# A change to a kernel

A Trainium2 kernel in raw Bass. Each change is traced through the code before it is run; then its result is given, and at the end why.

## The inputs

From the reference program:

~~~python
kernel_name = 'mk_hybrid_d1_jaxref_r8_7d6f32'
~~~

The reference program's inputs, by name, type and shape:

~~~text
L0_attn_a_x: float32 [8, 512, 128]
L0_attn_a_gamma: float32 [128]
L0_attn_a_beta: float32 [128]
L0_attn_a_W_in: float32 [128, 512]
L0_attn_a_W_conv: float32 [256, 4]
L0_attn_a_b_conv: float32 [256]
L0_attn_a_W_x: float32 [256, 40]
L0_attn_a_W_dt: float32 [8, 256]
L0_attn_a_b_dt: float32 [256]
L0_attn_a_A_log: float32 [256, 16]
L0_attn_a_Dskip: float32 [256]
L0_attn_a_W_out: float32 [256, 128]
L0_attn_b_W1: float32 [128, 512]
L0_attn_b_b1: float32 [512]
L0_attn_b_W2: float32 [128, 512]
L0_attn_b_b2: float32 [512]
L0_attn_b_Wz: float32 [512, 512]
L0_attn_b_bz: float32 [512]
L0_attn_b_Wh: float32 [512, 512]
L0_attn_b_bh: float32 [512]
L0_attn_b_Wo: float32 [512, 128]
L0_attn_b_bo: float32 [128]
L0_ffn_w_up: float32 [512, 128]
L0_ffn_w_down: float32 [128, 512]
~~~

## The kernel

This version passes the check below. Parts that the changes do not touch are left out, as marked.

~~~python
from contextlib import ExitStack
import concourse.bass as bass
from concourse import mybir
F32 = mybir.dt.float32
F32R = mybir.dt.float32r
ALU = mybir.AluOpType
ACT = mybir.ActivationFunctionType
AX_X = mybir.AxisListType.X
P = 128
ROWS, SEQ, D = 8, 512, 128
TILES = SEQ // P
INNER = 256
HALVES = INNER // P
STATE = 16
TAPS = 4
RANK = 8
FF = 512
FB = FF // P
LN_EPS = 1e-5
RMS_EPS = 1e-8
SCAN = 4
BACK = SCAN + STATE
SLOTS = BACK + 3
GATE_SLOTS, KEEP_SLOTS, NEW_SLOTS = (4, 6, 9, 14), (5, 7, 10, 15), (5, 7, 12, 16)
LAG = {"a": 1, "b": 2, "c": 3}
FIRST_FULL = 3
ROUNDS = ROWS + 3
BANKS = (["a.norm1", "c.up1", "c.up3", "a.up1", "a.up3", "b.h0", "b.h1", "a.sumsq", "a.down",
          "c.sumsq", "c.down", "a.norm2", "b.norm3", "a.in0", "a.in2", "a.in4", "a.in6"],
         ["c.up0", "c.up2", "a.up0", "a.up2", "b.z0", "b.z1", "b.z2", "b.h2", "b.z3", "b.h3",
          "b.out", "a.in1", "a.in3", "a.in5", "a.in7"])
WORK_BANK = {p: k for k in range(2) for p in BANKS[k]}
def mark(i, product):
    def there(r):
        return [p for p in BANKS[WORK_BANK[product]] if LAG[p[0]] <= r < LAG[p[0]] + ROWS]
# ... lines 36 to 38 left out
    before = sum(len(there(r)) for r in range(FIRST_FULL))
    return (i - FIRST_FULL) * len(every) + before + every.index(product) + 1
def build(nc, x, gamma, beta, W_in, W_conv, b_conv, W_x, W_dt, b_dt, A_log, Dskip, W_out,
          W1, b1, W2, b2, Wz, bz, Wh, bh, Wo, bo, w_up, w_down, out):
    ctx = ExitStack()
    with ctx:
        def sb(name, shape, dt=F32):
            return ctx.enter_context(nc.sbuf_tensor(name, shape, dt))
        def sem(name):
            return ctx.enter_context(nc.semaphore(name))
        def flat(a):
            return a.rearrange("p a b -> p (a b)")
# ... lines 51 to 57 left out
        b_conv_c, b_dt_c = sb("b_conv_c", [P, HALVES]), sb("b_dt_c", [P, HALVES])
# ... lines 59 to 69 left out
        b1_c, b2_c, bz_c, bh_c = (sb(n, [P, FB]) for n in ("b1_c", "b2_c", "bz_c", "bh_c"))
# ... lines 71 to 89 left out
        b_all = sb("b_all", [P, 2, SEQ])
        inflow = sb("inflow", [P, 2, HALVES, SEQ])
        state = sb("state", [P, 3, HALVES, SEQ])
        sp_relu = dtu
# ... lines 94 to 100 left out
        NORMS = (1, 2, 3)
# ... lines 102 to 111 left out
        act_b = sb("act_b", [P, FB, SEQ])
        square_c = sb("square_c", [P, FB, SEQ])
# ... lines 114 to 118 left out
        rms = {c: sb("rms_" + c, [P, TILES]) for c in "ac"}
        rden = {c: sb("rden_" + c, [P, TILES]) for c in "ac"}
        rscale = {c: sb("rscale_" + c, [P, TILES]) for c in "ac"}
        in_f = act_b
        in_hi, in_lo = sb("in_hi", [P, FB, SEQ], F32R), sb("in_lo", [P, FB, SEQ], F32R)
        skip_f = sb("skip_f", [P, FB, SEQ])
        gate = sb("gate", [P, 2, SEQ])
# ... lines 126 to 132 left out
        def pb(name, shape):
            return ctx.enter_context(nc.psum_tensor(name, shape, F32))
        dA = pb("dA", [P, HALVES, SEQ])
        b_ps, c_ps = pb("b_ps", [P, SEQ]), pb("c_ps", [P, SEQ])
# ... lines 137 to 157 left out
        s_xdbl, s_xdhi, s_xdlo = sem("xdbl_full"), sem("xd_hi_ready"), sem("xd_lo_ready")
        s_dtp, s_sparg, s_spexp, s_spln = (sem("dt_full"), sem("softplus_args"), sem("softplus_exp"),
                                           sem("softplus_ln"))
        s_dt, s_dtu, s_zero = sem("dt_ready"), sem("dtu_ready"), sem("zero_ready")
        s_bps, s_cps, s_ball = sem("b_full"), sem("c_full"), sem("b_copied")
        s_dA, s_inflow, s_scan, s_read, s_acc = (sem("decay_ready"), sem("inflow_ready"), sem("scan_done"),
                                                 sem("read_ready"), sem("acc_done"))
# ... lines 165 to 174 left out
        s_inlo, s_keep, s_gate1, s_hid, s_mixed, s_x2b = (sem("in_lo_ready"), sem("keep_ready"), sem("gate1_ready"),
                                                          sem("hid_ready"), sem("mixed_ready"), sem("x2b_ready"))
        def wait(eng, s, value):
            if not (isinstance(value, int) and value == 0):
                eng.wait_ge(s, value)
        def full(eng, i, p):
            wait(eng, s_full[WORK_BANK[p]], mark(i, p))
        def evacuated(eng, i, p):
            wait(eng, s_evac[WORK_BANK[p]], mark(i, p))
        def bank_free(eng, i, p):
            wait(eng, s_evac[WORK_BANK[p]], mark(i, p) - 1)
        def work_of(p):
            return work[WORK_BANK[p]]
        def made(p):
            return s_full[WORK_BANK[p]], 1
        def emptied(p):
            return s_evac[WORK_BANK[p]], 1
        def cols(j):
            return slice(j * P, (j + 1) * P)
        def rounds(eng, pre, mix, a, b, c, extra=None):
            def one(i, parts):
                for s in range(SLOTS):
                    if "p" in parts:
                        pre(i + 1, s)
                    if "m" in parts:
                        mix(i, s)
                    if "a" in parts:
                        a(i, i - 1, s)
                    if "c" in parts:
                        c(i, i - 3, s)
                    if "b" in parts:
                        b(i, i - 2, s)
                    if extra is not None and isinstance(i, int) and i >= 0:
                        extra(i, s)
            one(-1, "p")
            one(0, "pm")
            one(1, "pma")
            one(2, "pmab")
            with eng.Fori(FIRST_FULL, ROWS - 1) as i:
                one(i, "pmabc")
            one(ROWS - 1, "mabc")
            one(ROWS, "abc")
            one(ROWS + 1, "bc")
            one(ROWS + 2, "c")
        block = ctx.enter_context(nc.Block())
        W_MIX, W_TAIL = 16 * (9 + 2 + 4), 16 * (9 + TILES)
# ... lines 221 to 227 left out
            def store(i, t):
                evacuated(sp, i, "c.down")
                sp.dma_start(out[bass.ds(t, 1), :, :].rearrange("a (j p) d -> (a p) j d", p=P), out_tok[:, :, :]
                             ).then_inc(s_out, 16)
# ... lines 232 to 272 left out
        def _(pool):
# ... lines 274 to 309 left out
            def mix_inflow(b, n):
                pool.wait_ge(s_ball, STATE * b + n + 1)
                pool.wait_ge(s_scan, STATE * b + n - 1)
                pool.tensor_tensor(inflow[:, n % 2, :, :], dtu[:, :, :],
                                   b_all[:, n % 2, :].unsqueeze(1).broadcast_to([P, HALVES, SEQ]), ALU.mult
                                   ).then_inc(s_inflow, 1)
            def pre(b, s):
                if s == 16:
                    mix_root(b)
                if s == 20:
                    mix_h_lo(b)
            def mix(b, s):
                n = s - SCAN
                if s == 1:
                    mix_base(b)
                if 1 <= n < STATE - 1:
                    mix_inflow(b, n + 1)
            def norm_root(t, m):
                pool.wait_ge(s_vv[m], t + 1)
                pool.tensor_tensor(flat(root[m][:, :, :]), flat(vv[m][:, :, :]),
                                   (minus_half if m == 2 else plus_half)[:, :], ALU.pow).then_inc(s_root[m], 1)
            def ffn_sumsq(t, c):
                sq = square[c]
                pool.wait_ge(s_sq[c], FB * t + 4)
                pool.tensor_tensor(sq[:, 0:2, :], sq[:, 0:2, :], sq[:, 2:4, :], ALU.add).then_inc(s_sq2[c], 1)
                pool.wait_ge(s_sq2[c], t + 1)
                pool.tensor_tensor(sq_sum[c], sq[:, 0, :], sq[:, 1, :], ALU.add).then_inc(s_sqsum[c], 1)
            def ffn_rms(i, c):
                evacuated(pool, i, c + ".sumsq")
                pool.tensor_tensor(rms[c][:, :], ms[c][:, :], plus_half[:, 0:TILES], ALU.pow).then_inc(s_rms[c], 1)
            def gru_in_lo(i, j):
                evacuated(pool, i, "a.in%d" % j)
                pool.tensor_tensor(in_lo[:, j, :], in_f[:, j, :], in_hi[:, j, :].bitcast(F32), ALU.subtract
                                   ).then_inc(s_inlo, 1)
            def gru_keep(t, j):
                pool.wait_ge(s_gate1, FB * t + j + 1)
                if j >= 2:
                    pool.wait_ge(s_hid, FB * t + j - 1)
                pool.sem_inc(s_passed)
                pool.tensor_scalar(keep[:, j % 2, :], gate[:, j % 2, :], -0.5, 1.0, ALU.mult, ALU.add
                                   ).then_inc(s_keep, 1)
            def x2b(i, t):
                evacuated(pool, i, "a.down")
                if not isinstance(i, int) or i >= LAG["b"]:
                    evacuated(pool, i, "b.out")
                pool.tensor_tensor(x2b_tok[:, :, :], x2_tok[:, :, :], bo_tok[:, :, :], ALU.add).then_inc(s_x2b, 1)
            def a(i, t, s):
                if s == 0:
                    norm_root(t, 1)
                if s == 6:
                    ffn_sumsq(t, "a")
                if s == 9:
                    ffn_rms(i, "a")
                if s == 12:
                    norm_root(t, 2)
                if s == 19:
                    x2b(i, t)
                if s == 22:
                    for j in range(FB):
                        gru_in_lo(i, j)
            def b(i, t, s):
                if s in KEEP_SLOTS:
                    gru_keep(t, KEEP_SLOTS.index(s))
                if s == 18:
                    norm_root(t, 3)
            def c(i, t, s):
                if s == 8:
                    ffn_sumsq(t, "c")
                if s == 13:
                    ffn_rms(i, "c")
# ... lines 380 to 383 left out
        def _(act):
            def prepare(i, s):
                if (i, s) == (0, SCAN + 1):
                    act.wait_ge(s_w_tail, W_TAIL)
# ... lines 388 to 397 left out
            def mix_h(b):
                act.wait_ge(s_ht, b + 1)
                act.activation(h_f, b_ps[:, :], ACT.Identity, bias=beta_c[:, 0:1], scale=gamma_c[:, 0:1])
                act.activation(h_hi[:, :], b_ps[:, :], ACT.Identity, bias=beta_c[:, 0:1], scale=gamma_c[:, 0:1]
                               ).then_inc(s_hhi, 1)
            def mix_z(b, i):
                act.wait_ge(s_z, 2 * b + 2 - i)
                act.activation(flat(z_tok[:, 2 * i:2 * i + 2, :]), y_ps[i][:, :], ACT.Silu).then_inc(s_ztok, 1)
            def mix_u(b, h):
                act.wait_ge(s_conv, HALVES * TAPS * b + HALVES * (TAPS - 1) + h + 1)
                act.activation(u[:, h, :], conv[:, h, :], ACT.Silu).then_inc(s_u, 1)
            def mix_xd(b):
                act.wait_ge(s_xdbl, b + 1)
                act.activation(xd[:, :], b_ps[:, :], ACT.Copy).then_inc(s_xdhi, 1)
            def mix_softplus(b):
                for h in range(HALVES):
                    act.wait_ge(s_dtp, HALVES * b + h + 1)
                    act.activation(sp_relu[:, h, :], dA[:, h, :], ACT.Relu, bias=b_dt_c[:, h:h + 1])
                    act.activation(sp_abs[:, h, :], dA[:, h, :], ACT.Abs, bias=b_dt_c[:, h:h + 1]
                                   ).then_inc(s_sparg, 1)
                act.wait_ge(s_sparg, HALVES * b + HALVES)
                act.activation(sp_abs, sp_abs, ACT.Exp, scale=-1.0).then_inc(s_spexp, 1)
                act.wait_ge(s_spexp, b + 1)
                act.activation(sp_abs, sp_abs, ACT.Ln, bias=1.0).then_inc(s_spln, 1)
            def mix_b(b, n):
                act.wait_ge(s_bps, STATE * b + n + 1)
                if n >= 2:
                    act.wait_ge(s_inflow, STATE * b + n - 1)
                act.activation(b_all[:, n % 2, :], b_ps[:, :], ACT.Copy).then_inc(s_ball, 1)
            def mix_decay(b, n):
                if n == 0:
                    act.wait_ge(s_dt, b + 1)
                    act.wait_ge(s_zero, b + 1)
                else:
                    act.wait_ge(s_scan, STATE * b + n)
                act.activation(dA[:, 0, :], dt[:, 0, :], ACT.Exp, scale=decay_c[:, 0, n:n + 1])
                act.activation(dA[:, 1, 1:SEQ], dt[:, 1, 1:SEQ], ACT.Exp, scale=decay_c[:, 1, n:n + 1]
                               ).then_inc(s_dA, 1)
            def mix_gated(b, h):
                act.wait_ge(s_gt, HALVES * b + h + 1)
                act.activation(gated[:, h, :], (b_ps, c_ps)[h][:, :], ACT.Copy).then_inc(s_gated, 1)
            def pre(b, s):
                if s == 19:
                    mix_h(b)
            def mix(b, s):
                n = s - SCAN
                if s == 0:
                    mix_u(b, 0)
                    mix_u(b, 1)
                    mix_z(b, 1)
                    mix_z(b, 0)
                if s == 1:
                    mix_xd(b)
                if s == 3:
                    mix_softplus(b)
                    mix_b(b, 0)
                    mix_b(b, 1)
                    mix_decay(b, 0)
                if 0 <= n < STATE - 1:
                    mix_decay(b, n + 1)
                if 0 <= n < STATE - 2:
                    mix_b(b, n + 2)
                if s == BACK + 1:
                    mix_gated(b, 0)
                    mix_gated(b, 1)
            def norm_hi(i, m):
                p = {1: "a.norm1", 2: "a.norm2", 3: "b.norm3"}[m]
                full(act, i, p)
                act.activation(n_hi[m][:, :], work_of(p)[:, :], ACT.Copy).then_inc(s_nhi[m], 1)
            def ffn_gelu(i, c, j):
                p = c + ".up%d" % j
                full(act, i, p)
                act.activation(gelu[c][:, j, :], work_of(p)[:, :], ACT.Gelu).then_inc(*emptied(p))
            def ffn_square(i, c, j):
                evacuated(act, i, c + ".up%d" % j)
                act.activation(square[c][:, j, :], gelu[c][:, j, :], ACT.Square).then_inc(s_sq[c], 1)
            def gru_in(i, j):
                p = "a.in%d" % j
                full(act, i, p)
                if j < FB:
                    act.activation(in_f[:, j, :], work_of(p)[:, :], ACT.Silu, bias=b1_c[:, j:j + 1])
                    act.activation(in_hi[:, j, :], work_of(p)[:, :], ACT.Silu, bias=b1_c[:, j:j + 1]
                                   ).then_inc(*emptied(p))
                else:
                    act.activation(skip_f[:, j - FB, :], work_of(p)[:, :], ACT.Silu, bias=b2_c[:, j - FB:j - FB + 1]
                                   ).then_inc(*emptied(p))
            def gru_gate(i, t, j):
                p = "b.z%d" % j
                full(act, i, p)
                if j >= 2:
                    evacuated(act, i, "b.h%d" % (j - 2))
                    act.wait_ge(s_keep, FB * t + j - 1)
                act.activation(gate[:, j % 2, :], work_of(p)[:, :], ACT.Tanh, scale=0.5, bias=bzh_c[:, j:j + 1]
                               ).then_inc(*emptied(p))
                evacuated(act, i, p)
                act.activation(gate[:, j % 2, :], gate[:, j % 2, :], ACT.Copy, bias=1.0).then_inc(s_gate1, 1)
            def a(i, t, s):
                if s == 1:
                    norm_hi(i, 1)
                if s == 2:
                    for j in range(FB):
                        ffn_gelu(i, "a", j)
                if s in (4, 5):
                    ffn_square(i, "a", 2 * s - 8)
                    ffn_square(i, "a", 2 * s - 7)
                if s == 16:
                    norm_hi(i, 2)
                if s in (21, 22):
                    for j in range(4 * (s - 21), 4 * (s - 21) + 4):
                        gru_in(i, j)
            def b(i, t, s):
                if s in GATE_SLOTS:
                    gru_gate(i, t, GATE_SLOTS.index(s))
                if s == 19:
                    norm_hi(i, 3)
            def c(i, t, s):
                if s == 1:
                    act.wait_ge(s_inlo, FB * (min(t + 2, ROWS) if isinstance(t, int) else t + 2))
                    for j in range(FB):
                        ffn_gelu(i, "c", j)
                if s in (6, 7):
                    ffn_square(i, "c", 2 * s - 12)
                    ffn_square(i, "c", 2 * s - 11)
# ... lines 521 to 524 left out
        def _(dve):
# ... lines 526 to 585 left out
            def mix_conv(b):
                if not (isinstance(b, int) and b == 0):
                    dve.wait_ge(s_acc, STATE * b - 1)
                for s in range(TAPS):
                    for h in range(HALVES):
                        w = taps_c[:, h, TAPS - 1 - s:TAPS - s]
                        if s == 0:
                            dve.wait_ge(s_xi, HALVES * b + h + 1)
                            dve.tensor_scalar(conv[:, h, :], dA[:, h, :], w, b_conv_c[:, h:h + 1], ALU.mult, ALU.add
                                              ).then_inc(s_conv, 1)
                        else:
                            dve.wait_ge(s_conv, HALVES * TAPS * b + HALVES * (s - 1) + h + 1)
                            dve.scalar_tensor_tensor(conv[:, h, s:SEQ], dA[:, h, 0:SEQ - s], w, conv[:, h, s:SEQ],
                                                     ALU.mult, ALU.add).then_inc(s_conv, 1)
            def mix_skip(b):
                dve.wait_ge(s_u, HALVES * b + HALVES)
                for h in range(HALVES):
                    last = dve.tensor_scalar(skip_u[:, h, :], u[:, h, :], skip_c[:, h:h + 1], None, ALU.mult)
                last.then_inc(s_skip, 1)
            def mix_xd_lo(b):
                dve.wait_ge(s_xdhi, b + 1)
                for q in (32, 96):
                    last = dve.tensor_tensor(xd[q:q + 32, :], b_ps[q:q + 32, :], xd[q:q + 32, :].bitcast(F32),
                                             ALU.subtract)
                last.then_inc(s_xdlo, 1)
            def mix_zero(b):
                dve.wait_ge(s_sparg, HALVES * b + HALVES)
                dve.tensor_scalar(dA[:, 1, 0:1], ones[:, 0:1], 0.0, None, ALU.mult).then_inc(s_zero, 1)
            def mix_dt(b):
                dve.wait_ge(s_spln, b + 1)
                wait(dve, s_dA, STATE * b)
                dve.tensor_tensor(dt[:, :, :], sp_relu[:, :, :], sp_abs, ALU.add).then_inc(s_dt, 1)
                dve.wait_ge(s_dt, b + 1)
                dve.tensor_tensor(dtu[:, :, :], dt[:, :, :], u[:, :, :], ALU.mult).then_inc(s_dtu, 1)
            def mix_inflow(b, n):
                dve.wait_ge(s_dtu, b + 1)
                dve.wait_ge(s_ball, STATE * b + n + 1)
                if n == 0:
                    wait(dve, s_mix, b)
                else:
                    dve.wait_ge(s_y0, b + 1)
                dve.tensor_tensor(inflow[:, n, :, :], dtu[:, :, :],
                                  b_all[:, n, :].unsqueeze(1).broadcast_to([P, HALVES, SEQ]), ALU.mult
                                  ).then_inc(s_inflow, 1)
            def mix_scan(b, n):
                dve.wait_ge(s_dA, STATE * b + n + 1)
                dve.wait_ge(s_inflow, STATE * b + n + 1)
                if n >= 3:
                    dve.wait_ge(s_acc, STATE * b + n - 2)
                dve.tensor_tensor_scan(flat(state[:, n % 3, :, :]), flat(dA[:, :, :]), flat(inflow[:, n % 2, :, :]),
                                       0.0, ALU.mult, ALU.add).then_inc(s_scan, 1)
            def mix_read(b, n):
                dve.wait_ge(s_scan, STATE * b + n + 1)
                dve.wait_ge(s_cps, STATE * b + n + 1)
                dve.tensor_tensor(state[:, n % 3, :, :], state[:, n % 3, :, :],
                                  c_ps[:, :].unsqueeze(1).broadcast_to([P, HALVES, SEQ]), ALU.mult
                                  ).then_inc(s_read, 1)
            def mix_gate(b):
                dve.wait_ge(s_acc, STATE * b + STATE)
                dve.wait_ge(s_ztok, 2 * b + 2)
                for i in range(2):
                    at = flat(z_tok[:, 2 * i:2 * i + 2, :])
                    dve.tensor_tensor(at, y_ps[i][:, :], at, ALU.mult).then_inc(s_gtok, 1)
            def mix_x1(b):
                dve.wait_ge(s_mix, b + 1)
                dve.wait_ge(s_base, b + 1)
                dve.tensor_tensor(flat(x1_tok[:, :, :]), y_ps[0][:, :], flat(base_tok[:, :, :]), ALU.add
                                  ).then_inc(s_x1, 1)
            def pre(b, s):
                if s == 16:
                    mix_norm(b)
                if s == 17:
                    mix_apply(b)
                if s == BACK + 1:
                    mix_conv(b)
            def mix(b, s):
                n = s - SCAN
                if s == 1:
                    mix_xd_lo(b)
                    mix_skip(b)
                if s == 3:
                    mix_zero(b)
                    mix_dt(b)
                    mix_inflow(b, 0)
                    mix_inflow(b, 1)
                if 0 <= n < STATE:
                    mix_scan(b, n)
                if 1 <= n <= STATE:
                    mix_read(b, n - 1)
                if s == BACK:
                    mix_gate(b)
                if s == BACK + 2:
                    mix_x1(b)
            def norm_stats(t, m, src):
                for j in range(TILES):
                    last = dve.bn_stats(stat[m][:, j, :], src[:, j, :])
                last.then_inc(s_stat[m], 1)
                dve.wait_ge(s_stat[m], t + 1)
                dve.sem_inc(s_passed)
                for j in range(TILES):
                    last = dve.bn_aggr(mv[m][:, j, :], stat[m][:, j, :])
                last.then_inc(s_mv[m], 1)
                dve.wait_ge(s_mv[m], t + 1)
                for k, eps in enumerate((LN_EPS, LN_EPS) if m == 2 else (0.0, LN_EPS)):
                    last = dve.tensor_scalar(vv[m][:, k, :], mv[m][:, :, 1], eps, None, ALU.add)
                last.then_inc(s_vv[m], 1)
            def norm_apply(t, m, src):
                dve.wait_ge(s_root[m], t + 1)
                by = root[m][:, 0, :]
                if m != 2:
                    dve.scalar_tensor_tensor(den[m][:, :], root[m][:, 1, :], RMS_EPS, root[m][:, 0, :],
                                             ALU.mult, ALU.add).then_inc(s_den[m], 1)
                    dve.wait_ge(s_den[m], t + 1)
                    dve.reciprocal(scale[m][:, :], den[m][:, :]).then_inc(s_scale[m], 1)
                    dve.wait_ge(s_scale[m], t + 1)
                    by = scale[m]
                for j in range(TILES):
                    last = dve.tensor_scalar(n_tok[:, j, :], src[:, j, :], mv[m][:, j, 0:1], by[:, j:j + 1],
                                             ALU.subtract, ALU.mult)
                last.then_inc(s_ntok[m], 1)
            def norm_lo(i, t, m):
                p = {1: "a.norm1", 2: "a.norm2", 3: "b.norm3"}[m]
                dve.wait_ge(s_nhi[m], t + 1)
                dve.tensor_tensor(n_lo[m][:, :], work_of(p)[:, :], n_hi[m][:, :].bitcast(F32), ALU.subtract
                                  ).then_inc(*emptied(p))
# ... lines 711 to 715 left out
            def ffn_out(i, t, c, src, dst):
                p = c + ".down"
                dve.wait_ge(s_rms[c], t + 1)
                dve.tensor_scalar(rden[c][:, :], rms[c][:, :], RMS_EPS, None, ALU.add).then_inc(s_rden[c], 1)
                dve.wait_ge(s_rden[c], t + 1)
                dve.reciprocal(rscale[c][:, :], rden[c][:, :]).then_inc(s_rscale[c], 1)
# ... lines 722 to 724 left out
                    last = dve.scalar_tensor_tensor(dst[:, j, :], work_of(p)[:, cols(j)], rscale[c][:, j:j + 1],
                                                    src[:, j, :], ALU.mult, ALU.add)
                last.then_inc(*emptied(p))
            def gru_new(i, t, j):
                p = "b.h%d" % j
                full(dve, i, p)
                dve.wait_ge(s_gate1, FB * t + j + 1)
                dve.scalar_tensor_tensor(mixed[:, j, :], work_of(p)[:, :], bh_c[:, j:j + 1], gate[:, j % 2, :],
                                         ALU.add, ALU.mult).then_inc(*emptied(p))
            def gru_scan(i, t, j):
                evacuated(dve, i, "b.h%d" % j)
                dve.wait_ge(s_keep, FB * t + j + 1)
                dve.tensor_tensor_scan(mixed[:, j, :], keep[:, j % 2, :], mixed[:, j, :], 0.0,
                                       ALU.mult, ALU.add).then_inc(s_hid, 1)
            def gru_mixed(t, j):
                dve.wait_ge(s_hid, FB * t + j + 1)
                dve.scalar_tensor_tensor(mixed[:, j, :], mixed[:, j, :], 0.5, skip_f[:, j, :], ALU.mult, ALU.add
                                         ).then_inc(s_mixed, 1)
            def gru_out(i, t):
                full(dve, i, "b.out")
                dve.wait_ge(s_x2b, t + 1)
                dve.wait_ge(s_out, 16 * t + 16)
                dve.tensor_tensor(flat(x3_tok[:, :, :]), work_of("b.out")[:, :], flat(x2b_tok[:, :, :]), ALU.add
                                  ).then_inc(*emptied("b.out"))
            def a(i, t, s):
                if s == 0:
                    dve.wait_ge(s_x1, t + 1)
                    norm_stats(t, 1, x1_tok)
                    norm_apply(t, 1, x1_tok)
                if s == 1:
                    norm_lo(i, t, 1)
                if s == 8:
                    ffn_ms(i, "a")
                if s == 11:
                    ffn_out(i, t, "a", x1_tok, x2_tok)
                    evacuated(dve, i, "a.down")
                    norm_stats(t, 2, x2_tok)
                if s == 13:
                    norm_apply(t, 2, x2_tok)
                if s == 17:
                    norm_lo(i, t, 2)
            def b(i, t, s):
                if s in NEW_SLOTS:
                    j = NEW_SLOTS.index(s)
                    gru_new(i, t, j)
                    gru_scan(i, t, j)
                    gru_mixed(t, j)
                if s == 18:
                    gru_out(i, t)
                    evacuated(dve, i, "b.out")
                    norm_stats(t, 3, x3_tok)
                if s == 19:
                    norm_apply(t, 3, x3_tok)
                if s == 20:
                    norm_lo(i, t, 3)
            def c(i, t, s):
                if s == 12:
                    ffn_ms(i, "c")
                if s == 15:
                    ffn_out(i, t, "c", x3_tok, out_tok)
# ... lines 785 to 788 left out
        def _(pe):
            def three(dst, w_hi, w_lo, r_hi, r_lo, start=True, stop=True):
                pe.matmul(dst, w_hi, r_hi, start=start, stop=False)
                pe.matmul(dst, w_lo, r_hi, start=False, stop=False)
                return pe.matmul(dst, w_hi, r_lo, start=False, stop=stop)
            def prepare(i, s):
                if (i, s) == (0, SCAN + 3):
                    pe.wait_ge(s_abs, 2)
# ... lines 797 to 817 left out
            def mix_in(b):
                pe.wait_ge(s_hhi, b + 1)
                pe.wait_ge(s_hlo, b + 1)
                wait(pe, s_scan, STATE * b)
                for h in range(HALVES):
                    three(dA[:, h, :], win_hi[:, cols(h)], win_lo[:, cols(h)], h_hi[:, :], h_lo[:, :]
                          ).then_inc(s_xi, 1)
            def mix_zin(b, i):
                if i == 1:
                    wait(pe, s_gtok, 2 * b)
                else:
                    wait(pe, s_x1, b)
                for j in (2 * i, 2 * i + 1):
                    at = slice((j % 2) * INNER, (j % 2 + 1) * INNER)
                    last = three(y_ps[i][:, at], h_hi[:, cols(j)], h_lo[:, cols(j)],
                                 win_hi[:, INNER:2 * INNER], win_lo[:, INNER:2 * INNER])
                last.then_inc(s_z, 1)
            def mix_xdbl(b):
                pe.wait_ge(s_u, HALVES * b + HALVES)
                for h in range(HALVES):
                    last = pe.matmul(b_ps[:, :], wx_rep[:, h, :], u[:, h, :], start=(h == 0), stop=(h == HALVES - 1))
                last.then_inc(s_xdbl, 1)
            def mix_dtp(b):
                pe.wait_ge(s_xdlo, b + 1)
                for h in range(HALVES):
                    pe.matmul(dA[:, h, :], wdt_hi[:, cols(h)], xd[:, :], start=True, stop=False)
                    pe.matmul(dA[:, h, :], wdt_lo[:, cols(h)], xd[:, :], start=False, stop=True).then_inc(s_dtp, 1)
            def y_region(j, h):
                at = (j % 2) * INNER + h * P
                return y_ps[j // 2][:, at:at + P]
            def mix_skip(b):
                pe.wait_ge(s_skip, b + 1)
                pe.wait_ge(s_ztok, 2 * b + 2)
                for j in range(TILES):
                    for h in range(HALVES):
                        last = pe.matmul(y_region(j, h), skip_u[:, h, cols(j)], ident[:, :], is_transpose=True,
                                         start=(j % 2 == 0 and h == 0), stop=False, skip_group_check=True)
                last.then_inc(s_y0, 1)
            def mix_bn(b, n):
                if n:
                    pe.wait_ge(s_ball, STATE * b + n)
                pe.matmul(b_ps[:, :], pick[:, n:n + 1].broadcast_to([P, P]), xd[:, :], start=True, stop=True).then_inc(s_bps, 1)
            def mix_cn(b, n):
                if n:
                    pe.wait_ge(s_read, STATE * b + n)
                pe.matmul(c_ps[:, :], pick[:, STATE + n:STATE + n + 1].broadcast_to([P, P]), xd[:, :], start=True, stop=True).then_inc(s_cps, 1)
            def mix_acc(b, n):
                pe.wait_ge(s_read, STATE * b + n + 1)
                for h in range(HALVES):
                    for j in range(TILES):
                        last = pe.matmul(y_region(j, h), state[:, n % 3, h, cols(j)], ident[:, :], is_transpose=True,
                                         start=False, stop=(n == STATE - 1), skip_group_check=True)
                last.then_inc(s_acc, 1)
            def mix_gt(b):
                pe.wait_ge(s_gtok, 2 * b + 2)
                if isinstance(b, int) and b == ROWS - 1:
                    pe.wait_ge(s_ball, STATE * b + STATE)
                else:
                    pe.wait_ge(s_hhi, b + 2)
                for h in range(HALVES):
                    for j in range(TILES):
                        last = pe.transpose((b_ps, c_ps)[h][:, cols(j)], gated_tok[:, j, cols(h)], ident[:, :])
                    last.then_inc(s_gt, 1)
            def mix_out(b):
                pe.wait_ge(s_gated, HALVES * b + HALVES)
                for j in range(TILES):
                    for h in range(HALVES):
                        last = pe.matmul(y_ps[0][:, cols(j)], gated[:, h, cols(j)], wout_sb[:, h, :],
                                         start=(h == 0), stop=(h == HALVES - 1))
                last.then_inc(s_mix, 1)
            def pre(b, s):
                if s == 19:
                    mix_ht(b)
                if s == BACK:
                    mix_in(b)
                if s == BACK + 2:
                    mix_zin(b, 1)
            def mix(b, s):
                n = s - SCAN
                if s == 0:
                    mix_zin(b, 0)
                if s == 1:
                    mix_xdbl(b)
                if s == 2:
                    mix_dtp(b)
                if s == 3:
                    mix_bn(b, 0)
                    mix_skip(b)
                    mix_bn(b, 1)
                    mix_cn(b, 0)
                if 0 <= n < STATE - 2:
                    mix_bn(b, n + 2)
                if 1 <= n <= STATE:
                    if n < STATE:
                        mix_cn(b, n)
                    mix_acc(b, n - 1)
                if s == BACK + 1:
                    mix_gt(b)
                if s == BACK + 2:
                    mix_out(b)
            def norm_t(i, t, m):
                p = {1: "a.norm1", 2: "a.norm2", 3: "b.norm3"}[m]
                pe.wait_ge(s_ntok[m], t + 1)
                bank_free(pe, i, p)
                for j in range(TILES):
                    last = pe.transpose(work_of(p)[:, cols(j)], n_tok[:, j, :], ident[:, :])
                last.then_inc(*made(p))
            def ffn_up(i, c, j):
                p = c + ".up%d" % j
                m = {"a": 1, "c": 3}[c]
                if j == 0:
                    if c == "a":
                        evacuated(pe, i, "a.norm1")
                    else:
                        evacuated(pe, i - 1, "b.norm3")
                bank_free(pe, i, p)
                pe.matmul(work_of(p)[:, :], up_t[:, cols(j)], n_hi[m][:, :], start=True, stop=False)
                pe.matmul(work_of(p)[:, :], up_t[:, cols(j)], n_lo[m][:, :], start=False, stop=True
                          ).then_inc(*made(p))
            def ffn_down(i, c, part):
                p = c + ".down"
                if part == 0:
                    evacuated(pe, i, c + ".up2")
                    evacuated(pe, i, c + ".up3")
                    bank_free(pe, i, p)
                for k in range(FB):
                    last = pe.matmul(work_of(p)[:, cols(part)], gelu[c][:, k, cols(part)], down_t[:, k, :],
                                     start=(k == 0), stop=(k == FB - 1))
                if part == TILES - 1:
                    last.then_inc(*made(p))
            def ffn_sumsq(i, t, c):
                p = c + ".sumsq"
                pe.wait_ge(s_sqsum[c], t + 1)
                bank_free(pe, i, p)
                for j in range(TILES):
                    last = pe.matmul(work_of(p)[:, j:j + 1], sq_sum[c][:, cols(j)], ones[:, 0:1],
                                     start=True, stop=True)
                last.then_inc(*made(p))
            def gru_in(i, j):
                p = "a.in%d" % j
                if j == 0:
                    evacuated(pe, i, "a.norm2")
                bank_free(pe, i, p)
                three(work_of(p)[:, :], w12_hi[:, cols(j)], w12_lo[:, cols(j)], n_hi[2][:, :], n_lo[2][:, :]
                      ).then_inc(*made(p))
            def gru_gate(i, t, which, j, k):
                p = "b.%s%d" % (which, j)
                if p == "b.z0":
                    pe.wait_ge(s_inlo, FB * t + k + 1)
                if k == 0:
                    bank_free(pe, i, p)
                at = (which == "h") * FF + j * P
                last = three(work_of(p)[:, :], wzh_hi[:, k, at:at + P], wzh_lo[:, k, at:at + P],
                             in_hi[:, k, :], in_lo[:, k, :], start=(k == 0), stop=(k == FB - 1))
                if k == FB - 1:
                    last.then_inc(*made(p))
            def gru_out(i, t, part):
                p = "b.out"
                if part == 0:
                    pe.wait_ge(s_mixed, FB * t + FB)
                    bank_free(pe, i, p)
                for k in range(FB):
                    last = pe.matmul(work_of(p)[:, cols(part)], mixed[:, k, cols(part)], wo_sb[:, k, :],
                                     start=(k == 0), stop=(k == FB - 1))
                if part == TILES - 1:
                    last.then_inc(*made(p))
            GATES_AT = {3: ("z", 0, (0, 1, 2, 3)), 4: ("h", 0, (0, 1, 2, 3)), 5: ("z", 1, (0, 1, 2, 3)),
                        6: ("h", 1, (0, 1, 2, 3)), 7: ("z", 2, (0, 1)), 8: ("z", 2, (2, 3)),
                        10: ("h", 2, (0, 1)), 11: ("h", 2, (2, 3)), 13: ("z", 3, (0, 1, 2, 3)),
                        15: ("h", 3, (0, 1, 2, 3))}
            def a(i, t, s):
                if s == 1:
                    norm_t(i, t, 1)
                if s == 2:
                    for j in range(FB):
                        ffn_up(i, "a", j)
                if s == 8:
                    ffn_sumsq(i, t, "a")
                if s in (9, 10):
                    ffn_down(i, "a", 2 * (s - 9))
                    ffn_down(i, "a", 2 * (s - 9) + 1)
                if s == 16:
                    norm_t(i, t, 2)
                if s in (21, 22):
                    for j in range(4 * (s - 21), 4 * (s - 21) + 4):
                        gru_in(i, j)
            def b(i, t, s):
                if s in GATES_AT:
                    which, j, blocks = GATES_AT[s]
                    for k in blocks:
                        gru_gate(i, t, which, j, k)
                if s == 17:
                    for part in range(TILES):
                        gru_out(i, t, part)
                if s == 19:
                    norm_t(i, t, 3)
            def c(i, t, s):
                if s == 1:
                    for j in range(FB):
                        ffn_up(i, "c", j)
                if s == 11:
                    ffn_sumsq(i, t, "c")
                if s in (12, 14):
                    ffn_down(i, "c", s - 12)
                    ffn_down(i, "c", s - 11)
# ... lines 1023 to 1025 left out
            pe.wait_ge(s_wdt, 1)
            pe.wait_ge(s_pick, 1)
            pe.wait_ge(s_A, 1)
            rounds(pe, pre, mix, a, b, c, prepare)
_INS = ["x", "gamma", "beta", "W_in", "W_conv", "b_conv", "W_x", "W_dt", "b_dt", "A_log", "Dskip", "W_out",
        "W1", "b1", "W2", "b2", "Wz", "bz", "Wh", "bh", "Wo", "bo", "w_up", "w_down"]
def kernel(**inputs):
    import numpy as np
    import concourse.bacc as bacc
    from concourse import mybir
    from concourse.bass_utils import run_bass_kernel_spmd
    nc = bacc.Bacc("TRN2", target_bir_lowering=False, num_devices=1)
    short = {}
    for name, a in inputs.items():
        for prefix in ("L0_attn_a_", "L0_attn_b_", "L0_ffn_"):
            if name.startswith(prefix):
                short[name[len(prefix):]] = np.ascontiguousarray(a)
    arrays, args = {}, []
    for name in _INS:
        a = short[name]
        arrays[f"in_{name}"] = a
        args.append(nc.dram_tensor(f"in_{name}", a.shape, mybir.dt.from_np(a.dtype), kind="ExternalInput").ap())
    x = short["x"]
    args.append(nc.dram_tensor("out_x", x.shape, mybir.dt.from_np(x.dtype), kind="ExternalOutput").ap())
    build(nc, *args)
    r = run_bass_kernel_spmd(nc, [arrays], core_ids=[0])
    return r.results[0]["out_x"]
~~~

## The check

Each version is built for the chip and then run in the instruction-level simulator with its race detector on. The run must end, and the outputs must be finite and agree with the reference within bounds. A version can fail by a data race, a semaphore race, a deadlock, NaN or inf, wrong values, a read of memory that it has not written, or a refusal by the build. The simulator fills memory that was never written with NaN and refuses most reads of bytes that still belong to an earlier tile. The race detector takes semaphore waits and drains, with what follows from them, as order. Queue order serves between TensorE's matmuls and transposes, except in the row-tile case below; on another engine it does not order a compute instruction's write after an earlier compute instruction's read, whatever the distance. It also counts as data races, when nothing orders them, two engines on one PSUM bank and 32-partition quadrant, reads included; two matmuls from different row tiles of one tiling mode into one bank and quadrant; and two Pool instructions in which different Q7 cores both read or both write the same 16 partitions, the cores being counted from each operand's start partition. A wait on an engine's compute instruction covers its earlier compute instructions. Most reads of SBUF or PSUM bytes last written under another tensor's name are refused, padding included.

## Change 1, to the kernel above

~~~diff
--- before.py
+++ after.py
@@ -20,13 +20,13 @@
 RMS_EPS = 1e-8
 SCAN = 4
 BACK = SCAN + STATE
-SLOTS = BACK + 3
+SLOTS = BACK + 4
 GATE_SLOTS, KEEP_SLOTS, NEW_SLOTS = (4, 6, 9, 14), (5, 7, 10, 15), (5, 7, 12, 16)
 LAG = {"a": 1, "b": 2, "c": 3}
 FIRST_FULL = 3
 ROUNDS = ROWS + 3
-BANKS = (["a.norm1", "c.up1", "c.up3", "a.up1", "a.up3", "b.h0", "b.h1", "a.sumsq", "a.down",
-          "c.sumsq", "c.down", "a.norm2", "b.norm3", "a.in0", "a.in2", "a.in4", "a.in6"],
+BANKS = (["c.up1", "a.norm1", "c.up3", "a.up1", "a.up3", "b.h0", "b.h1", "a.sumsq", "a.down",
+          "c.sumsq", "c.down", "a.norm2", "a.in0", "a.in2", "a.in4", "a.in6", "b.norm3"],
          ["c.up0", "c.up2", "a.up0", "a.up2", "b.z0", "b.z1", "b.z2", "b.h2", "b.z3", "b.h3",
           "b.out", "a.in1", "a.in3", "a.in5", "a.in7"])
 WORK_BANK = {p: k for k in range(2) for p in BANKS[k]}
@@ -119,7 +119,7 @@
         rms = {c: sb("rms_" + c, [P, TILES]) for c in "ac"}
         rden = {c: sb("rden_" + c, [P, TILES]) for c in "ac"}
         rscale = {c: sb("rscale_" + c, [P, TILES]) for c in "ac"}
-        in_f = act_b
+        in_f = square_c
         in_hi, in_lo = sb("in_hi", [P, FB, SEQ], F32R), sb("in_lo", [P, FB, SEQ], F32R)
         skip_f = sb("skip_f", [P, FB, SEQ])
         gate = sb("gate", [P, 2, SEQ])
@@ -158,6 +158,8 @@
         s_xdbl, s_xdhi, s_xdlo = sem("xdbl_full"), sem("xd_hi_ready"), sem("xd_lo_ready")
         s_dtp, s_sparg, s_spexp, s_spln = (sem("dt_full"), sem("softplus_args"), sem("softplus_exp"),
                                            sem("softplus_ln"))
+        s_relu = sem("relu_ready")
+        s_inhi = sem("in_hi_ready")
         s_dt, s_dtu, s_zero = sem("dt_ready"), sem("dtu_ready"), sem("zero_ready")
         s_bps, s_cps, s_ball = sem("b_full"), sem("c_full"), sem("b_copied")
         s_dA, s_inflow, s_scan, s_read, s_acc = (sem("decay_ready"), sem("inflow_ready"), sem("scan_done"),
@@ -191,7 +193,7 @@
             return s_evac[WORK_BANK[p]], 1
         def cols(j):
             return slice(j * P, (j + 1) * P)
-        def rounds(eng, pre, mix, a, b, c, extra=None):
+        def rounds(eng, pre, mix, a, b, c, extra, late=None):
             def one(i, parts):
                 for s in range(SLOTS):
                     if "p" in parts:
@@ -204,6 +206,8 @@
                         c(i, i - 3, s)
                     if "b" in parts:
                         b(i, i - 2, s)
+                    if late is not None and "m" in parts:
+                        late(i, s)
                     if extra is not None and isinstance(i, int) and i >= 0:
                         extra(i, s)
             one(-1, "p")
@@ -338,7 +342,7 @@
                 evacuated(pool, i, c + ".sumsq")
                 pool.tensor_tensor(rms[c][:, :], ms[c][:, :], plus_half[:, 0:TILES], ALU.pow).then_inc(s_rms[c], 1)
             def gru_in_lo(i, j):
-                evacuated(pool, i, "a.in%d" % j)
+                pool.wait_ge(s_inhi, FB * (i - 1) + j + 1)
                 pool.tensor_tensor(in_lo[:, j, :], in_f[:, j, :], in_hi[:, j, :].bitcast(F32), ALU.subtract
                                    ).then_inc(s_inlo, 1)
             def gru_keep(t, j):
@@ -362,15 +366,15 @@
                     ffn_rms(i, "a")
                 if s == 12:
                     norm_root(t, 2)
-                if s == 19:
+                if s == 20:
                     x2b(i, t)
-                if s == 22:
+                if s == 23:
                     for j in range(FB):
                         gru_in_lo(i, j)
             def b(i, t, s):
                 if s in KEEP_SLOTS:
                     gru_keep(t, KEEP_SLOTS.index(s))
-                if s == 18:
+                if s == 19:
                     norm_root(t, 3)
             def c(i, t, s):
                 if s == 8:
@@ -412,7 +416,6 @@
             def mix_softplus(b):
                 for h in range(HALVES):
                     act.wait_ge(s_dtp, HALVES * b + h + 1)
-                    act.activation(sp_relu[:, h, :], dA[:, h, :], ACT.Relu, bias=b_dt_c[:, h:h + 1])
                     act.activation(sp_abs[:, h, :], dA[:, h, :], ACT.Abs, bias=b_dt_c[:, h:h + 1]
                                    ).then_inc(s_sparg, 1)
                 act.wait_ge(s_sparg, HALVES * b + HALVES)
@@ -421,8 +424,7 @@
                 act.activation(sp_abs, sp_abs, ACT.Ln, bias=1.0).then_inc(s_spln, 1)
             def mix_b(b, n):
                 act.wait_ge(s_bps, STATE * b + n + 1)
-                if n >= 2:
-                    act.wait_ge(s_inflow, STATE * b + n - 1)
+                act.wait_ge(s_inflow, STATE * b + n - 1)
                 act.activation(b_all[:, n % 2, :], b_ps[:, :], ACT.Copy).then_inc(s_ball, 1)
             def mix_decay(b, n):
                 if n == 0:
@@ -439,19 +441,17 @@
             def pre(b, s):
                 if s == 19:
                     mix_h(b)
+                if s == BACK + 3:
+                    mix_u(b, 0)
+                    mix_u(b, 1)
+                    mix_z(b, 1)
             def mix(b, s):
                 n = s - SCAN
                 if s == 0:
-                    mix_u(b, 0)
-                    mix_u(b, 1)
-                    mix_z(b, 1)
+                    mix_xd(b)
                     mix_z(b, 0)
-                if s == 1:
-                    mix_xd(b)
                 if s == 3:
                     mix_softplus(b)
-                    mix_b(b, 0)
-                    mix_b(b, 1)
                     mix_decay(b, 0)
                 if 0 <= n < STATE - 1:
                     mix_decay(b, n + 1)
@@ -475,8 +475,7 @@
                 p = "a.in%d" % j
                 full(act, i, p)
                 if j < FB:
-                    act.activation(in_f[:, j, :], work_of(p)[:, :], ACT.Silu, bias=b1_c[:, j:j + 1])
-                    act.activation(in_hi[:, j, :], work_of(p)[:, :], ACT.Silu, bias=b1_c[:, j:j + 1]
+                    act.activation(in_f[:, j, :], work_of(p)[:, :], ACT.Silu, bias=b1_c[:, j:j + 1]
                                    ).then_inc(*emptied(p))
                 else:
                     act.activation(skip_f[:, j - FB, :], work_of(p)[:, :], ACT.Silu, bias=b2_c[:, j - FB:j - FB + 1]
@@ -491,6 +490,7 @@
                                ).then_inc(*emptied(p))
                 evacuated(act, i, p)
                 act.activation(gate[:, j % 2, :], gate[:, j % 2, :], ACT.Copy, bias=1.0).then_inc(s_gate1, 1)
+            IN_AT = {21: (0, 1), 22: (2, 3, 4, 5), 23: (6, 7)}
             def a(i, t, s):
                 if s == 1:
                     norm_hi(i, 1)
@@ -502,19 +502,17 @@
                     ffn_square(i, "a", 2 * s - 7)
                 if s == 16:
                     norm_hi(i, 2)
-                if s in (21, 22):
-                    for j in range(4 * (s - 21), 4 * (s - 21) + 4):
-                        gru_in(i, j)
+                for j in IN_AT.get(s, ()):
+                    gru_in(i, j)
             def b(i, t, s):
                 if s in GATE_SLOTS:
                     gru_gate(i, t, GATE_SLOTS.index(s))
-                if s == 19:
+                if s == 23:
                     norm_hi(i, 3)
             def c(i, t, s):
-                if s == 1:
-                    act.wait_ge(s_inlo, FB * (min(t + 2, ROWS) if isinstance(t, int) else t + 2))
-                    for j in range(FB):
-                        ffn_gelu(i, "c", j)
+                if s in (0, 1):
+                    ffn_gelu(i, "c", 2 * s)
+                    ffn_gelu(i, "c", 2 * s + 1)
                 if s in (6, 7):
                     ffn_square(i, "c", 2 * s - 12)
                     ffn_square(i, "c", 2 * s - 11)
@@ -608,7 +606,15 @@
                     last = dve.tensor_tensor(xd[q:q + 32, :], b_ps[q:q + 32, :], xd[q:q + 32, :].bitcast(F32),
                                              ALU.subtract)
                 last.then_inc(s_xdlo, 1)
+            def mix_relu(b, h):
+                dve.wait_ge(s_dtp, HALVES * b + h + 1)
+                dve.tensor_scalar(sp_relu[:, h, :], dA[:, h, :], b_dt_c[:, h:h + 1], 0.0, ALU.add, ALU.max
+                                  ).then_inc(s_relu, 1)
+            def mix_b(b, n):
+                dve.wait_ge(s_bps, STATE * b + n + 1)
+                dve.tensor_copy(b_all[:, n, :], b_ps[:, :]).then_inc(s_ball, 1)
             def mix_zero(b):
+                dve.wait_ge(s_relu, HALVES * b + HALVES)
                 dve.wait_ge(s_sparg, HALVES * b + HALVES)
                 dve.tensor_scalar(dA[:, 1, 0:1], ones[:, 0:1], 0.0, None, ALU.mult).then_inc(s_zero, 1)
             def mix_dt(b):
@@ -660,10 +666,16 @@
                     mix_conv(b)
             def mix(b, s):
                 n = s - SCAN
+                if s == 0:
+                    mix_xd_lo(b)
                 if s == 1:
-                    mix_xd_lo(b)
                     mix_skip(b)
+                if s == 2:
+                    mix_relu(b, 0)
+                    mix_relu(b, 1)
+                    mix_b(b, 0)
                 if s == 3:
+                    mix_b(b, 1)
                     mix_zero(b)
                     mix_dt(b)
                     mix_inflow(b, 0)
@@ -674,7 +686,7 @@
                     mix_read(b, n - 1)
                 if s == BACK:
                     mix_gate(b)
-                if s == BACK + 2:
+                if s == BACK + 3:
                     mix_x1(b)
             def norm_stats(t, m, src):
                 for j in range(TILES):
@@ -725,6 +737,9 @@
                     last = dve.scalar_tensor_tensor(dst[:, j, :], work_of(p)[:, cols(j)], rscale[c][:, j:j + 1],
                                                     src[:, j, :], ALU.mult, ALU.add)
                 last.then_inc(*emptied(p))
+            def gru_in_hi(i, t, j):
+                evacuated(dve, i, "a.in%d" % j)
+                dve.tensor_copy(in_hi[:, j, :], in_f[:, j, :]).then_inc(s_inhi, 1)
             def gru_new(i, t, j):
                 p = "b.h%d" % j
                 full(dve, i, p)
@@ -763,19 +778,22 @@
                     norm_apply(t, 2, x2_tok)
                 if s == 17:
                     norm_lo(i, t, 2)
+                if s == 23:
+                    for j in range(FB):
+                        gru_in_hi(i, t, j)
             def b(i, t, s):
                 if s in NEW_SLOTS:
                     j = NEW_SLOTS.index(s)
                     gru_new(i, t, j)
                     gru_scan(i, t, j)
                     gru_mixed(t, j)
-                if s == 18:
+                if s == 19:
                     gru_out(i, t)
                     evacuated(dve, i, "b.out")
                     norm_stats(t, 3, x3_tok)
-                if s == 19:
+                if s == 22:
                     norm_apply(t, 3, x3_tok)
-                if s == 20:
+                if s == 23:
                     norm_lo(i, t, 3)
             def c(i, t, s):
                 if s == 12:
@@ -892,29 +910,32 @@
                     mix_in(b)
                 if s == BACK + 2:
                     mix_zin(b, 1)
+                if s == BACK + 3:
+                    mix_xdbl(b)
             def mix(b, s):
                 n = s - SCAN
                 if s == 0:
                     mix_zin(b, 0)
                 if s == 1:
-                    mix_xdbl(b)
+                    mix_dtp(b)
                 if s == 2:
-                    mix_dtp(b)
-                if s == 3:
                     mix_bn(b, 0)
                     mix_skip(b)
+                if s == 3:
                     mix_bn(b, 1)
                     mix_cn(b, 0)
                 if 0 <= n < STATE - 2:
                     mix_bn(b, n + 2)
+                if s == BACK + 1:
+                    mix_gt(b)
+                if s == BACK + 2:
+                    mix_out(b)
+            def late(b, s):
+                n = s - SCAN
                 if 1 <= n <= STATE:
                     if n < STATE:
                         mix_cn(b, n)
                     mix_acc(b, n - 1)
-                if s == BACK + 1:
-                    mix_gt(b)
-                if s == BACK + 2:
-                    mix_out(b)
             def norm_t(i, t, m):
                 p = {1: "a.norm1", 2: "a.norm2", 3: "b.norm3"}[m]
                 pe.wait_ge(s_ntok[m], t + 1)
@@ -985,6 +1006,7 @@
                         6: ("h", 1, (0, 1, 2, 3)), 7: ("z", 2, (0, 1)), 8: ("z", 2, (2, 3)),
                         10: ("h", 2, (0, 1)), 11: ("h", 2, (2, 3)), 13: ("z", 3, (0, 1, 2, 3)),
                         15: ("h", 3, (0, 1, 2, 3))}
+            IN_AT = {21: (0, 1), 22: (2, 3, 4, 5, 6, 7)}
             def a(i, t, s):
                 if s == 1:
                     norm_t(i, t, 1)
@@ -998,23 +1020,22 @@
                     ffn_down(i, "a", 2 * (s - 9) + 1)
                 if s == 16:
                     norm_t(i, t, 2)
-                if s in (21, 22):
-                    for j in range(4 * (s - 21), 4 * (s - 21) + 4):
-                        gru_in(i, j)
+                for j in IN_AT.get(s, ()):
+                    gru_in(i, j)
             def b(i, t, s):
                 if s in GATES_AT:
                     which, j, blocks = GATES_AT[s]
                     for k in blocks:
                         gru_gate(i, t, which, j, k)
-                if s == 17:
-                    for part in range(TILES):
-                        gru_out(i, t, part)
-                if s == 19:
+                if s in (17, 18):
+                    gru_out(i, t, 2 * (s - 17))
+                    gru_out(i, t, 2 * (s - 17) + 1)
+                if s == 23:
                     norm_t(i, t, 3)
             def c(i, t, s):
-                if s == 1:
-                    for j in range(FB):
-                        ffn_up(i, "c", j)
+                if s in (0, 1):
+                    ffn_up(i, "c", 2 * s)
+                    ffn_up(i, "c", 2 * s + 1)
                 if s == 11:
                     ffn_sumsq(i, t, "c")
                 if s in (12, 14):
@@ -1026,7 +1047,7 @@
             pe.wait_ge(s_wdt, 1)
             pe.wait_ge(s_pick, 1)
             pe.wait_ge(s_A, 1)
-            rounds(pe, pre, mix, a, b, c, prepare)
+            rounds(pe, pre, mix, a, b, c, prepare, late)
 _INS = ["x", "gamma", "beta", "W_in", "W_conv", "b_conv", "W_x", "W_dt", "b_dt", "A_log", "Dskip", "W_out",
         "W1", "b1", "W2", "b2", "Wz", "bz", "Wh", "bh", "Wo", "bo", "w_up", "w_down"]
 def kernel(**inputs):
~~~

### Trace

1. Hunks in order.
- `SLOTS` 23 to 24. `BANKS[0]` is reordered (`c.up1` first, `b.norm3` last), which moves the `mark` values on `s_full`/`s_evac`.
- `in_f` now aliases `square_c`.
- New semaphores `s_relu`, `s_inhi`.
- `rounds`: `extra` loses its default; a `late` hook is added.
- Pool: `gru_in_lo` waits `s_inhi`; `x2b` to slot 20, `gru_in_lo` to 23, `norm_root(t, 3)` to 19.
- ACT `mix_softplus` loses the Relu read of `dA`. `mix_b` always waits `s_inflow`.
- ACT slots: `mix_u`, `mix_z(b,1)` to pre 23; `mix_xd` to 0; `mix_b(b,0/1)` removed.
- ACT `gru_in` loses the `in_hi` write; `IN_AT`; `norm_hi(3)` to 23; c gelus in slots 0, 1, with the `s_inlo` wait removed.
- DVE: new `mix_relu` (reads PSUM `dA`), `mix_b` (reads `b_ps`), `gru_in_hi`; `mix_zero` waits `s_relu`; slots move.
- PE: `mix_xdbl` to pre 23, `mix_dtp` to 1, `mix_bn(0)`/`mix_skip` to 2; `mix_cn`/`mix_acc` into `late`; `gru_in`, `gru_out`, `norm_t(3)`, c `ffn_up` move.

2. Does a call of `rounds` break without the default? PE passes `prepare, late`. The calls for Pool, ACT and DVE are left out, so this is not decided from the printed lines.

3. Operand legality. `mix_relu` is a DVE `tensor_scalar` with one PSUM tensor input and an SBUF pointer `b_dt_c`, writing fp32 SBUF. `mix_b` copies PSUM to SBUF on DVE. `gru_in_hi` is a DVE copy of fp32 into F32R `in_hi`; the Trainium skill does not say how DVE treats that output dtype. No Pool operand lies in PSUM.

4. Bank 0 order on PE against the new list, full round. Slot 0: c.up0, c.up1. Slot 1: a.norm1, then c.up2, c.up3. Slot 2: a.up0..3. Then b.h0 (4), b.h1 (6), a.sumsq (8), a.down (9, 10), c.sumsq (11), c.down (12, 14), a.norm2 (16), a.in0 (21), a.in2/4/6 (22), b.norm3 (23). This equals the list. Bank 1: c.up0, c.up2, a.up0, a.up2, z0, z1, z2, h2, z3, h3, b.out (17, 18), a.in1/3/5/7, also equal.

5. Do the evacuations follow? ACT slot 0 empties c.up0, c.up1; slot 1 runs `norm_hi(1)`, DVE `norm_lo` empties a.norm1, then c.up2, c.up3. At the end ACT runs in6, in7, then `norm_hi(3)` in slot 23, and DVE `norm_lo(3)` follows in slot 23. PE `norm_t(3)` needs `s_ntok[3]` from DVE slot 22, which needs `s_root[3]` from Pool slot 19, which needs DVE slot 19. Each producer sits earlier in slot order than its consumer.

6. The new reads of `dA`. `dA = pb("dA", [P, HALVES, SEQ])` is fp32, so each half is 512 × 4 = 2048 bytes per partition, one full bank over all 128 partitions. Round 0, b = 0:
- PE slot 1 `mix_dtp` raises `s_dtp` to 1 after h = 0 and to 2 after h = 1.
- DVE slot 2: `dve.wait_ge(s_dtp, HALVES * b + h + 1)`, then reads `dA[:, h, :]`, raising `s_relu` to 1, 2.
- ACT slot 3: `act.wait_ge(s_dtp, HALVES * b + h + 1)`, then the Abs reads `dA[:, h, :]`, raising `s_sparg` to 1, 2.
Both wait on the same PE values.

7. Is either read ordered after the other? The only wait on `s_relu` is in DVE's own `mix_zero`. ACT never waits on it.
- ACT's stream before the Abs in round 0: pre slot 23 `mix_u`, `mix_z(0,1)`; slot 0 `mix_xd` (waits `s_xdbl` 1), `mix_z(0,0)` (waits `s_z` 2). `prepare` acts in ACT's printed lines at slot 5; the rest of it is left out.
- The latest DVE instruction that PE has seen through `mix_dtp` is `mix_xd_lo` (`s_xdlo` 1), slot 0, before `mix_relu`.
- In the other direction, DVE before `mix_relu` has waited `s_xdhi` 1 and `s_u` 2, both ACT work earlier than the Abs. `s_sparg` is first awaited in `mix_zero`, after both relus.

8. Later rounds. At b = 4 both wait `s_dtp` 9 and 10; at b = 7, 15 and 16. ACT slots 0 to 2 then add gelus and `norm_hi(1)`. Those depend on PE `ffn_up(a)` in slot 2, which waits the evacuation of a.norm1 by DVE `norm_lo` in slot 1, still ahead of `mix_relu` in slot 2. No edge appears in any round.

9. Does read against read count? The Trainium skill, "PSUM — Partial Sum Buffer", states that two different engines on one bank and quadrant at once raise a collision error, ScalarE read with VectorE read included, and that guarding must be by bank. The check counts such a pair as a data race. In the passing code both reads were on ACT. Now DVE's relu and ACT's Abs share the bank of `dA[:, 0, :]` with nothing between them, from b = 0.

10. Could anything fail before that point? `mix_xdbl(0)` in pre slot 23 writes `b_ps` after `s_u` 2, and ACT's `mix_u` follows `mix_h`, the earlier reader of `b_ps`; a wait on the later instruction covers it. `mix_xd_lo` reads `b_ps` after `s_xdhi`, so ACT and DVE are serial on that bank. For b ≥ 1, `mix_xdbl(b)` comes in slot 23 after `mix_out` waited `s_gated` in slot 22, which covers ACT's `mix_gated` reads. These accesses are ordered.

11. `b_ps` and `s_ball`. `mix_bn(0,0)` follows `mix_dtp`, which waited `s_xdlo`. DVE `mix_b(0,0)` waits `s_bps` 1 and raises `s_ball` to 1; `mix_bn(0,1)` waits `s_ball` 1; DVE raises it to 2; `mix_bn(0,2)` waits 2; ACT `mix_b(0,2)` waits `s_bps` 3 and `s_inflow` 1. ACT covers n = 2..15, so the total stays 16 per row, and the increments from two engines are chained through PE.

12. `in_f = square_c`. ACT writes `in_f` in slots 21, 22. Pool's reads of `square_c` in slot 8 reach ACT through `s_sqsum`, PE slot 11 and later `full` waits. The next c squares (slots 6, 7) must follow the reads in `gru_in_hi` and `gru_in_lo`. ACT `gru_gate` slot 4 waits b.z0, where PE waited `s_inlo` up to `FB * t + 4`; Pool's lo waited `s_inhi`. In round 10 no b part runs, but the last a part was round 8 and round 9 covers it. `s_inhi` values: round 1 waits 1..4, round 8 waits 29..32, matching four DVE increments per round.

13. `late`. `mix_cn(b, n)` and `mix_acc(b, n-1)` keep their `s_read` waits and their slots 5..20; they only move behind the a, c, b matmuls. `mix_x1` in slot 23 waits `s_mix` from PE slot 22, and `mix_zin(b+1, 0)` waits `s_x1` in the next slot 0. PE pre slot 22 `mix_zin(b,1)` waits `s_gtok` from DVE slot 20. No cycle shows.

14. Weighing. The unordered pair of step 7 is structural: no wait connects DVE's `mix_relu` and ACT's Abs, so it holds on every schedule and is met in round 0, slots 2 and 3. The bank lists, semaphore counts and aliases traced above close. The missing default of step 2 rests on unseen lines and the F32R copy of step 3 is left open; neither is ranked above it. The forecast is a data race on the PSUM banks of `dA`.

Verdict before the run: it fails with a data race (chance of passing: 4 in 100).

### Result

The version failed with a data race.

~~~text
PsumBankConflict: PSUM bank conflict (core 0): Activation READ(dA) and the earlier DVE READ(dA) both use PSUM bank 0, partitions 0-31, and nothing orders them: the earlier instruction is DVE instruction #35 and engine Activation is only synchronized with DVE instructions through #32.
Prior Instruction I-1879 : DVE TensorScalarPtr wait:S[dt_full]>=1 out=[dt.float32@dtu_set:[[1024, 128], [1, 512]]] in=[dt.float32@dA_set:[[1024, 128], [1, 512]], dt.float32@b_dt_c_set:[[2, 128], [1, 1]], 0] op0=AluOpType.add reverse0=False op1=AluOpType.max reverse1=False apply_transpose=False is_tensor_scalar_addr=False is_scalar_tensor_tensor=False is_tensor_tensor_scan=False negate_second_output=False  update:S[relu_ready]++1
Current Instruction I-749 : ACT Activation wait:S[dt_full]>=1 out=[dt.float32@state_set+2048:[[3072, 128], [1, 512]]] in=[dt.float32@dA_set:[[1024, 128], [1, 512]], dt.float32@b_dt_c_set:[[2, 128], [1, 1]], 1, 0] func=ActivationFunctionType.Abs  update:S[softplus_args]++1
~~~

## Trying a fix

Steps 6, 7 and 9 found it: DVE #35 is `mix_relu(0, 0)`, ACT's read is the first Abs, both at `dt_full` 1 on bank 0; ACT knows DVE only through #32. Abs needs `s_relu` per half; that costs no cycle, since slot 2's relus never await Abs.

~~~diff
--- before.py
+++ after.py
@@ -417,4 +417,5 @@
                 for h in range(HALVES):
                     act.wait_ge(s_dtp, HALVES * b + h + 1)
+                    act.wait_ge(s_relu, HALVES * b + h + 1)
                     act.activation(sp_abs[:, h, :], dA[:, h, :], ACT.Abs, bias=b_dt_c[:, h:h + 1]
                                    ).then_inc(s_sparg, 1)
~~~

Each Abs now follows the relu of its own half, in every row, while `s_relu` gains exactly two per row from DVE. The other half lies in another bank. Relu's own wait is for `mix_dtp`, and the ACT work that DVE awaits ahead of it stands earlier than the Abs, so no cycle arises. The printed `b_ps` readers are chained through `s_ball` and `s_xdhi`. What remains is a hidden second fault in the moved slots, or in the left-out aliases of `square_c`, `act_b` and `u`. A pass is more likely than not. Chance of passing: 78 in 100.

The patched version passed the check.

The pass confirms that the missing order between relu and Abs was the fault and that no second one hid behind it in the simulator; the patched version was not run on a chip. The patch cures the fault and adds only the order of each Abs after DVE's queue up to the relu of its half. The kept `s_dtp` wait is redundant beside `s_relu`. "Never await Abs" holds within a row: a later row's relu follows the previous row's Abs through `mix_dtp`. No other printed place needs mending.

## Why change 1 failed

The deciding rule comes from the Trainium skill, "PSUM — Partial Sum Buffer": two engines may not use one bank and quadrant at once, even when both only read. Before the change the Relu and the Abs both ran on ACT, so no second engine read what `mix_dtp` left in `dA`.

On a chip the harm comes when the reads overlap: the page reports a collision error with status 1004 and mostly wrong read data (not run here).

The trace in hindsight. The forecast was right. Steps 6, 7 and 9 decided it. Step 8 overstates one link: only the a gelus depend on `ffn_up(a)`, while `norm_hi(1)` waits `norm_t(1)` and the c gelus wait `ffn_up(c)`; its conclusion stands. The last sentence of step 5 is too broad: `norm_root(t, 3)` on Pool shares slot 19 with the DVE work that it waits for, and `norm_t`, `norm_hi` and `norm_lo` of norm 3 all sit in slot 23. It is the waits that order them. Step 2 rested on left-out `rounds` calls, step 7 partly on left-out lines of `prepare`, and step 3 left the F32R copy in `gru_in_hi` open. The first run got past the build, which settles step 2. The patched version keeps that copy, the `square_c` alias and the bank lists, and its pass supports steps 3, 4 and 12 in the simulator.

To carry over. When a read of a PSUM tile moves from ScalarE to VectorE while ScalarE still reads the same bank, check that waits order one reader after the other, directly or through a third engine, unless the two keep to different quadrants. A shared wait on the producing matmul orders neither reader against the other.
